# A change to a kernel

A Trainium2 kernel in raw Bass. Each change is traced through the code before it is run; then its result is given, and at the end why.

## The inputs

The reference program's inputs, by name, type and shape:

~~~text
x: float32 [3125, 256]
src: int32 [103125]
dst: int32 [103125]
edge_attr_8: float32 [103125, 8]
edge_weight: float32 [103125]
L0_gnn_Wq: float32 [256, 256]
L0_gnn_Wk: float32 [256, 256]
L0_gnn_Wv: float32 [256, 256]
L0_gnn_Wo: float32 [256, 256]
L0_ffn_router_w1: float32 [256, 128]
L0_ffn_router_b1: float32 [128]
L0_ffn_router_w2: float32 [128, 6]
L0_ffn_router_b2: float32 [6]
L0_ffn_expert_w1: float32 [6, 256, 256]
L0_ffn_expert_b1: float32 [6, 256]
L0_ffn_expert_w2: float32 [6, 256, 256]
L0_ffn_expert_b2: float32 [6, 256]
L0_ffn_expert_w3: float32 [6, 256, 256]
L0_ffn_expert_b3: float32 [6, 256]
L1_gnn_weight: float32 [256, 256]
L1_gnn_attn_l: float32 [4, 64]
L1_gnn_attn_r: float32 [4, 64]
L1_ffn_Wr: float32 [256, 8]
L1_ffn_br: float32 [8]
L1_ffn_W1: float32 [8, 256, 256]
L1_ffn_b1: float32 [8, 256]
L1_ffn_g1: float32 [8, 256]
L1_ffn_be1: float32 [8, 256]
L1_ffn_m1: float32 [8, 256]
L1_ffn_v1: float32 [8, 256]
L1_ffn_W2: float32 [8, 256, 256]
L1_ffn_b2: float32 [8, 256]
L1_ffn_g2: float32 [8, 256]
L1_ffn_be2: float32 [8, 256]
L1_ffn_m2: float32 [8, 256]
L1_ffn_v2: float32 [8, 256]
L1_ffn_Wo: float32 [8, 256, 256]
L1_ffn_bo: float32 [8, 256]
L2_gnn_W: float32 [2, 128, 256]
L2_gnn_b: float32 [2, 128]
L2_gnn_a: float32 [2, 256]
L2_ffn_weight: float32 [256, 256]
L2_ffn_bias: float32 [256]
L3_gnn_W: float32 [256, 256]
L3_gnn_b: float32 [256]
L3_ffn_gamma: float32 [256]
L3_ffn_beta: float32 [256]
L3_ffn_Wr: float32 [256, 8]
L3_ffn_br: float32 [8]
L3_ffn_W1: float32 [8, 256, 512]
L3_ffn_b1: float32 [8, 512]
L3_ffn_W2: float32 [8, 512, 256]
L3_ffn_b2: float32 [8, 256]
~~~

## The kernel

This version passes the check below. Parts that the changes do not touch are left out, as marked.

~~~python
import concourse.bass as bass
from concourse import mybir
from contextlib import ExitStack
fp32 = mybir.dt.float32
i32 = mybir.dt.int32
bf16 = mybir.dt.bfloat16
ALU = mybir.AluOpType
ACT = mybir.ActivationFunctionType
AX = mybir.AxisListType
P = 128
N = 3125
F = 256
# ... lines 13 to 22 left out
    def sb(self, name, shape, dt=fp32):
        return self.ctx.enter_context(self.nc.sbuf_tensor(f"{self.name}_{name}", shape, dt))
# ... lines 25 to 38 left out
def fold_dots(dve, w, bias, dotv, dots, prod, nout):
    at = nout
    for v, (_, heads) in zip(dotv, dots):
        for of in [w[:, k, :] for k in range(2)] + ([bias] if bias is not None else []):
            dve.tensor_tensor(prod[:], of[:, 0:F], v[:], ALU.mult)
            dve.drain()
            dve.tensor_reduce(of[:, at:at + heads], prod[:].rearrange("p (h d) -> p h d", h=heads), AX.X, ALU.add)
# ... lines 46 to 49 left out
        def sb(part, shape):
            return ctx.enter_context(nc.sbuf_tensor(f"{name}_{part}", shape, fp32))
# ... lines 52 to 64 left out
def projection_phase(nc, name, ident_dram, a_dram, w_drams, out_drams, res_dram=None, bias_dram=None,
# ... lines 66 to 71 left out
    with ExitStack() as ctx:
# ... lines 73 to 113 left out
        def tiles_of(g):
            return slice(g * GROUP, (g + 1) * GROUP)
        with nc.Block() as block:
            @block.sync
            def _(sp):
# ... lines 119 to 136 left out
                for to, of in ahead:
                    sp.dma_start(to, of, allow_slow_non_contiguous=True).then_inc(ahead_loaded, 16)
# ... lines 139 to 159 left out
            def _(act):
                def read_numbers(g, i0, i1):
                    for i, (v, n0, n1) in list(enumerate(parts))[i0:i1]:
                        act.wait_ge(number_made, g * len(parts) + i + 1)
                        act.activation(numbers[:, v, g * GROUP * P + n0:g * GROUP * P + n1], p_number[:, 0:n1 - n0],
                                       ACT.Identity, bias=bias[:, nout + v:nout + v + 1]).then_inc(number_read, 1)
# ... lines 166 to 172 left out
                for g in range(GROUPS):
# ... lines 174 to 176 left out
                    act.activation(xT[g % 2][:].rearrange("p t k n -> p (t k n)"), tp[:, 0:2 * GROUP * P],
                                   ACT.Copy).then_inc(xT_ready, 1)
# ... lines 179 to 231 left out
            def _(dve):
# ... lines 233 to 244 left out
                def scale(g):
# ... lines 246 to 277 left out
                def prepare(g):
                    if not normalize:
                        measure(g)
                    scale(g)
# ... lines 282 to 288 left out
                for g in range(GROUPS):
# ... lines 290 to 295 left out
                    if g + 2 < GROUPS:
                        scale(g + 2)
# ... lines 298 to 300 left out
MIX = 4
def dense_moe_phase(nc, name, ident_dram, left, right, x_dram, nodes, router, w1, hidden_act, w2, w3, b3, beside,
# ... lines 303 to 312 left out
    with ExitStack() as ctx:
# ... lines 314 to 325 left out
        score = s.sb("score", [P, TILES, MIX])
# ... lines 327 to 382 left out
        def tiles_of(g):
            return slice(g * GROUP, (g + 1) * GROUP)
# ... lines 385 to 388 left out
        with nc.Block() as block:
            @block.sync
            def _(sp):
                sp.dma_start(nodes[:, tiles_of(0), :], rows(x_dram, 0, GROUP * P)).then_inc(row_loaded[0], 16)
                for to, of in loads:
                    sp.dma_start(to, of, allow_slow_non_contiguous=True).then_inc(const_loaded, 16)
                for to, of in by_feature:
                    sp.dma_start(to[:], of, allow_slow_non_contiguous=True).then_inc(features_loaded, 16)
                for e in range(Ex):
                    for to, of in ((wa, w1), (wb, w2), (wc, w3)):
                        sp.dma_start(to[:, e], of[e].rearrange("(k p) n -> p k n", p=P)).then_inc(weights_loaded[e], 16)
# ... lines 400 to 403 left out
                for to, of in ahead.loads:
                    sp.dma_start(to, of, allow_slow_non_contiguous=True).then_inc(ahead_loaded, 16)
# ... lines 406 to 412 left out
            def _(act):
# ... lines 414 to 416 left out
                def copy_turned(i):
                    act.wait_ge(turned, i + 1)
                    act.activation(all_xT[:, :, i * P:(i + 1) * P], turned_in(i).rearrange("p (k n) -> p k n", k=2),
                                   ACT.Copy).then_inc(xT_ready, 1)
                def exponentials(g):
                    act.wait_ge(shifted, g + 1)
                    act.activation(ex[:], z2[:], ACT.Exp).then_inc(exp_ready, 1)
                def hidden(g, e, layer):
                    j = HID * g + made(e, layer, 0) - MB
                    for t0, t1 in halves:
                        for m in range(MB):
                            act.wait_ge(hidden_product, j + 1)
                            act.activation((h1, h2)[layer][:, m, t0 * P:t1 * P], pA[:, j % 4, 0:(t1 - t0) * P],
                                           hidden_act[layer][0], bias=hb[layer][:, e, m:m + 1],
                                           scale=hs[layer][:, e, m:m + 1]).then_inc(hidden_ready, 1)
                            j += 1
                act.wait_ge(mix_shifted, 1)
                act.activation(alpha[:], score[:], ACT.Exp).then_inc(mix_ready, 1)
# ... lines 435 to 456 left out
            def _(pe):
# ... lines 458 to 474 left out
                def products(g, e, layer):
                    w = (wa, wb)[layer]
                    j = HID * g + made(e, layer, 0) - MB
                    for h, (t0, t1) in enumerate(halves):
                        if layer:
                            pe.wait_ge(hidden_ready, HID * g + made(e, 0, h))
                        for m in range(MB):
# ... lines 482 to 485 left out
                            for k in range(2):
                                of = h1[:, k, t0 * P:t1 * P] if layer else \
                                    all_xT[:, k, (g * GROUP + t0) * P:(g * GROUP + t1) * P]
                                last = nc.tensor.matmul(pA[:, j % 4, 0:(t1 - t0) * P], w[:, e, k, m * P:(m + 1) * P], of,
# ... lines 490 to 537 left out
            def _(dve):
# ... lines 539 to 623 left out
                dve.tensor_tensor(score[:], left[:, :, F:F + MIX], right[:, :, F + MIX:F + 2 * MIX], ALU.add)
                dve.drain()
                dve.scalar_tensor_tensor(score[:], score[:], 0.01, score[:], ALU.mult, ALU.max)
                dve.drain()
                dve.tensor_reduce(mix_top[:], score[:], AX.X, ALU.max)
                dve.drain()
                dve.tensor_tensor(score[:], score[:], by_tile(mix_top[:]), ALU.subtract).then_inc(mix_shifted, 1)
# ... lines 631 to 661 left out
def sparse_moe_phase(nc, name, ident_dram, before_dram, x_dram, out_dram, sorted_dram, router, gate, w1, act_1, b1,
# ... lines 663 to 675 left out
    with ExitStack() as ctx:
# ... lines 677 to 718 left out
        prior = s.sb("prior", [P, Ex, Ex])
# ... lines 720 to 723 left out
        over_all = s.sb("over", [P, GROUP, Ex, Ex])
# ... lines 725 to 829 left out
        def tiles_of(g):
            return slice(g * GROUP, (g + 1) * GROUP)
        def of_part(i):
            return slice(*parts[i])
# ... lines 834 to 857 left out
        with nc.Block() as block:
            @block.sync
            def _(sp):
# ... lines 861 to 870 left out
                for to, of in consts:
                    sp.dma_start(to, of, allow_slow_non_contiguous=True).then_inc(const_loaded, 16)
# ... lines 873 to 877 left out
                for to, of in weights:
                    sp.dma_start(to, of, allow_slow_non_contiguous=True).then_inc(weights_loaded, 16)
# ... lines 880 to 961 left out
            def _(act):
# ... lines 963 to 965 left out
                def exponentials(g):
                    for i in range(exps):
                        act.wait_ge(shifted, exps * g + i + 1)
                        act.activation(ex_all[:, 0:size(g)], z2_all[:, 0:size(g)], ACT.Exp).then_inc(exp_ready, 1)
                for step in range(PARTS + 1):
# ... lines 971 to 977 left out
                    if step < PARTS:
# ... lines 979 to 981 left out
                        act.activation(all_xT[:, :, 0:n * P].rearrange("p k (t n) -> p t k n", n=P),
                                       pX[:, 0:2 * n * P].rearrange("p (t k n) -> p t k n", k=2, n=P),
                                       ACT.Copy).then_inc(xT_ready, 1)
# ... lines 985 to 1119 left out
            def _(dve):
                def norm(g):
# ... lines 1122 to 1124 left out
                    for i in range(norms):
                        of = x if i == 0 else xn
                        for t in range(n):
                            dve.bn_stats(stats[:, t, :], of[:, at + t, 0:F])
# ... lines 1129 to 1135 left out
                        for t in range(n):
                            last = dve.tensor_scalar(xn[:, at + t, 0:F], of[:, at + t, 0:F], mv[:, t, 0:1],
# ... lines 1138 to 1148 left out
                def choose(g):
# ... lines 1150 to 1152 left out
                    over, same, numbered = (v[:, 0:n] for v in (over_all, same_all, numbered_all))
# ... lines 1154 to 1159 left out
                    for i in range(exps):
# ... lines 1161 to 1163 left out
                        if i == exps - 1:
                            zj = z.rearrange("p t (a e) -> p t a e", a=1).to_broadcast(pairs)
                            ze = z.rearrange("p t (e a) -> p t e a", a=1).to_broadcast(pairs)
                            dve.tensor_tensor(over, zj, ze, ALU.is_gt)
# ... lines 1168 to 1172 left out
                            dve.tensor_tensor(over, over, same, ALU.add)
                            dve.drain()
                            dve.tensor_reduce(both, over, AX.X, ALU.add)
# ... lines 1176 to 1350 left out
    def sb(name, shape):
        return ctx.enter_context(nc.sbuf_tensor(f"ffn0_{name}", shape, fp32))
# ... lines 1353 to 1382 left out
R = 8
SETS = 4
SLOTS = 64
MAIN = SLOTS // R
# ... lines 1387 to 1391 left out
HEADS = 8
HD = F // HEADS
MSG = HEADS * (HD + 1)
STATE = MSG + HEADS
EDGE = 1 + HEADS
BIG = 1e30
SCALE = float(HD) ** 0.5
ALL_BODIES = TILES * MAIN + 2 * SETS + SETS
def find_edges(nc, s, perm, edges_dram, edges, pen):
# ... lines 1401 to 1410 left out
    def compute(dve, g):
# ... lines 1412 to 1415 left out
        mine = slice(g * GROUP, (g + 1) * GROUP)
# ... lines 1417 to 1429 left out
def sorted_queries(scratch):
    return scratch[:].rearrange("p s b k -> p (s b k)")[:, 0:TILES * MSG].rearrange("p (t d) -> p t d", d=MSG)
def front_phase(nc, name, a, ends_dram, keys_dram, order_dram, perm, counts, natural, place, main_bodies, edges, kv_dram,
                q_dram, scratch, plan):
    with ExitStack() as ctx:
        s = Scope(nc, ctx, name)
        before = s.sb("before", [P, P])
# ... lines 1437 to 1459 left out
        past = scratch[:].rearrange("p s b k -> p (s b k)")[:, TILES * MSG:TILES * MSG + HALF_BODIES * TILES]\
# ... lines 1461 to 1472 left out
        record = s.sb("record", [P, TILES, 4 + MSG], i32)
        record_q = record[:].bitcast(fp32)[:, :, 4:4 + MSG]
# ... lines 1475 to 1492 left out
        og = [s.sb(f"og{v}", [P, GROUP, 2 * MSG]) for v in range(2)]
# ... lines 1494 to 1529 left out
        def tiles_of(g):
            return slice(g * GROUP, (g + 1) * GROUP)
        with nc.Block() as block:
            @block.sync
            def _(sp):
# ... lines 1535 to 1550 left out
                sp.dma_start(q, sorted_rows[:, :, 4:4 + MSG].bitcast(fp32)).then_inc(q_loaded, 16)
                sp.wait_ge(q_loaded, 16)
            @block.gpsimd
            def _(pool):
# ... lines 1555 to 1561 left out
                for v in range(2):
                    pool.memset(og[v][:].rearrange("p t (h d) -> p (t h) d", d=HD + 1)[:, :, HD], 1.0)
                pool.memset(record_q.rearrange("p t (h d) -> p t h d", d=HD + 1)[:, :, :, HD], 1.0)
# ... lines 1565 to 1587 left out
            def _(act):
# ... lines 1589 to 1591 left out
                def normalize(g):
# ... lines 1593 to 1595 left out
                    for t in range(GROUP):
                        last = act.activation(xn[g % 2][:, t, :], rows_in[g % 2][:, t, :], ACT.Identity,
                                              bias=moved[g % 2][:, t:t + 1], scale=rstd[g % 2][:, t:t + 1])
                    last.then_inc(xn_ready, 1)
                def copy_turned(g):
# ... lines 1601 to 1603 left out
                    act.activation(xT[g % 2][:].rearrange("p t k n -> p (t k n)"), tp[:, 0:2 * GROUP * P],
                                   ACT.Copy).then_inc(xT_ready, 1)
                def take(g, t):
# ... lines 1607 to 1610 left out
                    to = og[g % 2][:, t, :].rearrange("p (h d) -> p h d", d=HD + 1)
                    act.activation(to[:, :, 0:HD], po[at % 2][:, 0:2 * F].rearrange("p (h d) -> p h d", d=HD), ACT.Copy)
                    act.activation(record_q[:, at, :].rearrange("p (h d) -> p h d", d=HD + 1)[:, :, 0:HD],
                                   po[at % 2][:, 2 * F:3 * F].rearrange("p (h d) -> p h d", d=HD),
                                   ACT.Copy).then_inc(tile_out, 1)
# ... lines 1616 to 1687 left out
            def _(dve):
# ... lines 1689 to 1696 left out
                def scale(g):
# ... lines 1698 to 1704 left out
                def plan_bodies():
# ... lines 1706 to 1713 left out
                    for b in range(2):
                        mine = slice(b * HALF_BODIES, (b + 1) * HALF_BODIES)
# ... lines 1716 to 1740 left out
                for g in range(GROUPS):
# ... lines 1742 to 1747 left out
                    if g < GROUPS - 1:
                        scale(g)
                        measure(g + 1)
                for g in range(GROUPS):
                    if g == 3:
                        scale(GROUPS - 1)
# ... lines 1754 to 1784 left out
                dve.wait_ge(prefix_ready, 1)
                dve.tensor_copy(total[:], p_count[:, BUCKETS:2 * BUCKETS])
                dve.drain()
                dve.tensor_tensor_scan(summed[:], onesf[:], total[:], 0.0, ALU.mult, ALU.add)
                dve.drain()
                dve.scalar_tensor_tensor(offset[:], summed[:], -1.0, total[:], ALU.add, ALU.subtract)
                dve.drain()
                dve.tensor_tensor(offset[:], offset[:], p_count[:, 0:BUCKETS], ALU.add)
                dve.drain()
                for g in range(GROUPS):
                    of = run[:, :, tiles_of(g)]
                    dve.tensor_tensor(of, of, offset[:].rearrange("p (b a) -> p b a", a=1).to_broadcast([P, BUCKETS, GROUP]),
                                      ALU.add)
                    dve.drain()
                    dve.tensor_tensor(of, of, hot[:, :, tiles_of(g)], ALU.mult)
                    dve.drain()
                    dve.tensor_reduce(rankf[:, tiles_of(g)], of.rearrange("p b k -> p k b"), AX.X, ALU.add)
                    dve.drain()
                    dve.tensor_copy(place[:, tiles_of(g)], rankf[:, tiles_of(g)])
                    dve.drain().then_inc(place_ready, 1)
                for k in range(3):
                    dve.tensor_copy(perm[:, TILES + k, NODE:NODE + 1], node[:, 0:1])
                    dve.tensor_copy(perm[:, TILES + k, START:TARGET], spare[:, k, START:TARGET])
                    dve.tensor_copy(perm[:, TILES + k, TARGET:TARGET + 1], node[:, TILES:TILES + 1])
                dve.tensor_scalar(rank[:], body[:, 0:TILES], float(P), None, ALU.mult)
                dve.drain()
                for g in range(GROUPS):
                    dve.tensor_tensor(below[:], summed[:].rearrange("p (a b) -> p a b", a=1).to_broadcast([P, GROUP, BUCKETS]),
                                      rank[:, tiles_of(g)].rearrange("p (t a) -> p t a", a=1)
                                      .to_broadcast([P, GROUP, BUCKETS]), ALU.is_le)
                    dve.drain()
                    dve.tensor_reduce(higher[:, tiles_of(g)], below[:], AX.X, ALU.add)
                    dve.drain()
                dve.tensor_scalar(higher[:], higher[:], -1.0, float(BUCKETS - 1 + R - 1), ALU.mult, ALU.add)
                dve.drain()
                dve.tensor_scalar(main_i[:], higher[:], float(R), None, ALU.max)
                dve.drain()
                dve.tensor_scalar(main_i[:], main_i[:], R.bit_length() - 1, None, ALU.logical_shift_right)
                dve.drain()
                dve.tensor_scalar(main_bodies[:], main_i[:], float(MAIN), None, ALU.min)
                dve.drain()
                plan_bodies()
                dve.wait_ge(perm_loaded, 16)
                dve.tensor_copy(degf[:], perm[:, 0:TILES, DEGREE])
                dve.drain().then_inc(degf_ready, 1)
                mark_unused(dve, 0)
                dve.wait_ge(degrees_turned, 1)
                dve.tensor_reduce(most[:], p_degrees, AX.X, ALU.max).then_inc(most_ready, 1)
                mark_unused(dve, 1)
                dve.memset(workf[:], float(R))
                dve.drain()
                dve.wait_ge(most_turned, 1)
                dve.tensor_scalar(workf[:, 0:TILES], p_most, float(R - 1), float(R), ALU.add, ALU.max)
                dve.drain()
                dve.tensor_copy(bodies[:], workf[:])
                dve.drain()
                dve.tensor_scalar(bodies[:], bodies[:], R.bit_length() - 1, None, ALU.logical_shift_right)
                dve.drain()
                table = counts[:].rearrange("p (k c) -> p k c", c=2)
                dve.tensor_scalar(table[:, :, N_EXTRA], bodies[:], float(MAIN), 0.0, ALU.subtract, ALU.max)
                dve.drain()
                dve.tensor_copy(workf[:], table[:, :, N_EXTRA])
                dve.drain()
                dve.tensor_tensor_scan(sumf[:], onesf[0:1, 0:ALL_TILES], workf[:], 0.0, ALU.mult, ALU.add)
                dve.drain()
                dve.tensor_tensor(sumf[:], sumf[:], workf[:], ALU.subtract)
                dve.drain()
                dve.tensor_copy(table[:, :, EXTRA_BASE], sumf[:])
                for g in range(2, GROUPS):
                    mark_unused(dve, g)
def attention_phase(nc, name, a, edges, kv_dram, scratch, plan, state_dram):
    with ExitStack() as ctx:
        s = Scope(nc, ctx, name)
        q = sorted_queries(scratch)
        first, piece_of, tile_of, groups = plan
        all_got = s.sb("got", [P, SETS, R, 2 * MSG])
        got = [all_got[:, k] for k in range(SETS)]
        index = [s.sb(f"index{k}", [P, R], i32) for k in range(SETS)]
        prod = [s.sb(f"prod{v}", [P, R, HEADS, HD + 1]) for v in range(2)]
        score = [s.sb(f"score{v}", [P, R + 1, HEADS]) for v in range(2)]
# ... lines 1865 to 1870 stand in the diff
        p_stage = [s.ps(f"p_stage{v}", [P, 512]) for v in range(2)]
        p_q = [p_stage[v][:, 0:MSG] for v in range(2)]
        p_bias = [p_stage[v][:, MSG:MSG + R * HEADS] for v in range(2)]
        p_index = [p_stage[v][:, MSG + R * HEADS:MSG + R * EDGE] for v in range(2)]
        p_weight = [s.ps(f"p_weight{v}", [P, 512]) for v in range(2)]
        const_loaded = s.sem("const_loaded")
        scaled_ready = s.sem("scaled_ready")
        sums_cleared = s.sem("sums_cleared")
        sp_waited = s.sem("sp_waited")
        pool_waited = s.sem("pool_waited")
        index_ready = [s.sem(f"index_ready{k}") for k in range(SETS)]
        gathered = [s.sem(f"gathered{k}") for k in range(SETS)]
        staged = [s.sem(f"staged{k}") for k in range(SETS)]
        biased = [s.sem(f"biased{k}") for k in range(SETS)]
        shifted = [s.sem(f"shifted{k}") for k in range(SETS)]
        weights_ready = [s.sem(f"weights_ready{k}") for k in range(SETS)]
        msg_ready = [s.sem(f"msg_ready{k}") for k in range(SETS)]
        fade_ready = [s.sem(f"fade_ready{k}") for k in range(SETS)]
        summed = [s.sem(f"summed{k}") for k in range(SETS)]
        out_ready = [s.sem(f"out_ready{k}") for k in range(SETS)]
        stored = [s.sem(f"stored{k}") for k in range(SETS)]
        edge = edges[:].bitcast(fp32).rearrange("p t s c -> p (t s) c")
        def group_count(eng):
            return eng.value_load(groups[0:1, 0:1], min_val=1, max_val=TILES * MAIN // SETS)
        def piece(eng, b):
            return eng.value_load(piece_of[0:1, bass.ds(b, 1)], min_val=0, max_val=TILES * MAIN - 1)
        def rounds(eng):
            return eng.Fori(1, group_count(eng) + 1)
        with nc.Block() as block:
            @block.sync
            def _(sp):
                sp.dma_start(ident[:], a["ident"]).then_inc(const_loaded, 16)
                with rounds(sp) as g:
                    for k in range(SETS):
                        t = sp.value_load(tile_of[0:1, bass.ds(g * SETS + (k - SETS), 1)], min_val=0, max_val=TILES)
                        sp.wait_ge(out_ready[k], g + 1)
                        sp.sem_inc(sp_waited, 1)
                        sp.wait_ge(stored[k - 1], g * 16 + (16 if k == 0 else 32))
                        sp.dma_start(state_dram[bass.ds(t * P, P), :], out[k][:]).then_inc(stored[k], 16)
                last_round = group_count(sp)
                for k in range(SETS):
                    sp.wait_ge(stored[k], last_round * 16 + 32)
                    sp.sem_inc(sp_waited, 1)
            @block.gpsimd
            def _(pool):
                for k in range(SETS):
                    pool.sem_inc(stored[k], 32)
                    pool.sem_inc(summed[k], 1)
                    if k < SETS - 1:
                        pool.sem_inc(out_ready[k], 1)
                def wait_apart(sem, value):
                    pool.wait_ge(sem, value)
                    pool.sem_inc(pool_waited, 1)
                with rounds(pool) as g:
                    for k in range(SETS):
                        wait_apart(index_ready[k], g)
                        wait_apart(summed[k], g)
                        for r in range(R):
                            pool.indirect_dma_start(out=got[k][:, r, :], out_offset=None, in_=kv_dram,
                                                    in_offset=rows_at(index[k][:, r:r + 1])).then_inc(gathered[k], 16)
            @block.scalar
            def _(act):
                def find_index(k):
                    act.activation(index[k][:], p_index[k % 2], ACT.Copy).then_inc(index_ready[k], 1)
# ... lines 1935 to 1940 stand in the diff
                    act.activation(index[k][:], edge[:, bass.ds(piece(act, k) * R, R), 0], ACT.Copy).then_inc(index_ready[k], 1)
                act.wait_ge(staged[0], 1)
                add_bias(0)
                act.wait_ge(sums_cleared, 1)
                with rounds(act) as g:
                    for k in range(SETS):
                        b, v, after = g * SETS + (k - SETS), k % 2, (k + 1) % SETS
# ... lines 1948 to 1956 stand in the diff
                        add_bias(after)
                act.wait_ge(summed[SETS - 1], group_count(act) + 1)
                keep_sums(SETS - 1)
            @block.tensor
            def _(pe):
                def stage(b, k):
                    at, ahead = piece(pe, b), piece(pe, b + SETS)
                    nc.tensor.matmul(p_q[k % 2], scaled[:], q[:, bass.ds(at // MAIN, 1), :].rearrange("p a d -> p (a d)"),
                                     start=True, stop=True)
                    nc.tensor.matmul(p_bias[k % 2], ident[:], edge[:, bass.ds(at * R, R), 1:EDGE], start=True, stop=True)
                    nc.tensor.matmul(p_index[k % 2], ident[:], edge[:, bass.ds(ahead * R, R), 0], start=True, stop=True)\
                        .then_inc(staged[k], 1)
                pe.wait_ge(const_loaded, 16)
                pe.wait_ge(scaled_ready, 1)
                for k in range(2):
                    stage(k, k)
                with rounds(pe) as g:
                    for k in range(SETS):
                        b = g * SETS + (k - SETS)
                        pe.wait_ge(msg_ready[k], g)
                        pe.wait_ge(out_ready[k], g)
                        for r in range(R):
                            nc.tensor.matmul(p_out[k][:, 0:MSG], ident[:], got[k][:, r, MSG:2 * MSG], start=(r == 0), stop=False)
                        pe.wait_ge(fade_ready[k], g)
                        nc.tensor.matmul(p_out[k][:, 0:MSG], ident[:], faded[k % 2][:], start=False, stop=True).then_inc(summed[k], 1)
                        pe.wait_ge(index_ready[k], g + 1)
                        stage(b + 2, (k + 2) % SETS)
            @block.vector
            def _(dve):
                def over(ap, shape, pattern, **kw):
                    return ap.rearrange(pattern, **kw).to_broadcast(shape)
                dve.memset(score[0][:, R, :], -BIG)
                dve.memset(p_out[SETS - 1][:], 0.0)
                dve.drain().then_inc(sums_cleared, 1)
                dve.wait_ge(const_loaded, 16)
                dve.tensor_scalar(scaled[:], ident[:], SCALE, None, ALU.mult).then_inc(scaled_ready, 1)
                with rounds(dve) as g:
                    for k in range(SETS):
                        v = k % 2
                        keys = got[k][:, :, 0:MSG].rearrange("p r (h d) -> p r h d", h=HEADS)[:, :, :, 0:HD]
# ... lines 1997 to 2003 stand in the diff
                        dve.drain()
                        dve.tensor_reduce(score[v][:, 0:R, :].rearrange("p r h -> p (r h)"),
                                          prod[v][:].rearrange("p r h d -> p (r h) d"), AX.X, ALU.add)
                        dve.drain()
                        dve.tensor_reduce(peak[k], score[v][:].rearrange("p r h -> p h r"), AX.X, ALU.max)
                        dve.drain()
                        dve.tensor_tensor(score[v][:], score[v][:], over(peak[k], [P, R + 1, HEADS], "p (a h) -> p a h", a=1),
                                          ALU.subtract).then_inc(shifted[k], 1)
# ... lines 2012 to 2022 stand in the diff
        record = s.sb("record", [P, 4], i32)
        own = s.sb("own", [P, MSG])
        state = s.sb("state", [P, STATE])
        edgef = s.sb("edgef", [P, 1])
        endf = s.sb("endf", [P, 1])
        edge = s.sb("edge", [P, 1], i32)
        taken = s.sb("taken", [P, 1])
        pen = s.sb("pen", [P, 1])
        one_edge = s.sb("one_edge", [P, EDGE], i32)
        row = s.sb("row", [P, 2 * MSG])
        prod = s.sb("prod", [P, MSG])
        score = s.sb("score", [P, 2, HEADS])
        top = s.sb("top", [P, HEADS])
        weight = s.sb("weight", [P, 2, HEADS])
        record_ready = s.sem("record_ready")
        own_loaded = s.sem("own_loaded")
        state_loaded = s.sem("state_loaded")
        edge_ready = s.sem("edge_ready")
        edge_loaded = s.sem("edge_loaded")
        row_loaded = s.sem("row_loaded")
        shifted = s.sem("shifted")
        weight_ready = s.sem("weight_ready")
        tile_done = s.sem("tile_done")
        stored = s.sem("stored")
        pool_waited = s.sem("pool_waited")
        def slots(eng, body):
            total = eng.value_load(counts[0:1, (ALL_TILES - 1) * 2 + EXTRA_BASE:(ALL_TILES - 1) * 2 + EXTRA_BASE + 1],
                                   min_val=0, max_val=E)
            with eng.If(total > 0):
                with eng.Fori(0, TILES) as t:
                    n = eng.value_load(counts[0:1, bass.ds(t * 2 + N_EXTRA, 1)], min_val=0, max_val=E)
                    base = eng.value_load(counts[0:1, bass.ds(t * 2 + EXTRA_BASE, 1)], min_val=0, max_val=E)
                    with eng.If(n > 0):
                        body(t, n, base)
        with nc.Block() as block:
            @block.gpsimd
            def _(pool):
                def tile(t, n, base):
                    pool.wait_ge(record_ready, t + 1)
                    pool.sem_inc(pool_waited, 1)
                    pool.indirect_dma_start(out=own[:], out_offset=None, in_=q_dram,
                                            in_offset=rows_at(record[:, NODE:NODE + 1])).then_inc(own_loaded, 16)
                    pool.dma_start(state[:], state_dram[bass.ds(t * P, P), :]).then_inc(state_loaded, 16)
                    with pool.Fori(0, n * R) as i:
                        at = base * R + i + 1
                        pool.wait_ge(edge_ready, at)
                        pool.sem_inc(pool_waited, 1)
                        pool.indirect_dma_start(out=one_edge[:], out_offset=None, in_=edges_dram,
                                                in_offset=rows_at(edge[:, 0:1])).then_inc(edge_loaded, 16)
                        pool.wait_ge(edge_loaded, at * 16)
                        pool.sem_inc(pool_waited, 1)
                        pool.indirect_dma_start(out=row[:], out_offset=None, in_=kv_dram,
                                                in_offset=rows_at(one_edge[:, 0:1])).then_inc(row_loaded, 16)
                    pool.wait_ge(tile_done, t + 1)
                    pool.sem_inc(pool_waited, 1)
                    pool.dma_start(state_dram[bass.ds(t * P, P), :], state[:]).then_inc(stored, 16)
                    pool.wait_ge(stored, t * 16 + 16)
                slots(pool, tile)
            @block.scalar
            def _(act):
                def tile(t, n, base):
                    with act.Fori(0, n * R) as i:
                        at = base * R + i + 1
                        act.wait_ge(shifted, at)
                        act.activation(weight[:].rearrange("p a h -> p (a h)"), score[:].rearrange("p a h -> p (a h)"),
                                       ACT.Exp).then_inc(weight_ready, 1)
                slots(act, tile)
            @block.vector
            def _(dve):
                sums = state[:, 0:MSG].rearrange("p (h d) -> p h d", h=HEADS)
                peak = state[:, MSG:STATE]
                def over(ap, n):
                    return ap.rearrange("p (h a) -> p h a", a=1).to_broadcast([P, HEADS, n])
                def tile(t, n, base):
                    dve.tensor_copy(record[:].rearrange("p (a c) -> p a c", a=1), perm[:, bass.ds(t, 1), :])
                    dve.drain().then_inc(record_ready, 1)
                    dve.tensor_copy(edgef[:], record[:, START:START + 1])
                    dve.drain()
                    dve.tensor_tensor(endf[:], edgef[:], record[:, DEGREE:DEGREE + 1], ALU.add)
                    dve.drain()
# ... lines 2103 to 2106 left out
                    with dve.Fori(0, n * R) as i:
                        at = base * R + i + 1
# ... lines 2109 to 2115 left out
                        dve.scalar_tensor_tensor(prod[:], row[:, 0:MSG], SCALE, own[:], ALU.mult, ALU.mult)
                        dve.drain()
                        dve.tensor_reduce(score[:, 0, :], prod[:].rearrange("p (h d) -> p h d", h=HEADS)[:, :, 0:HD], AX.X,
                                          ALU.add)
                        dve.drain()
                        dve.tensor_tensor(score[:, 0, :], score[:, 0, :], one_edge[:].bitcast(fp32)[:, 1:EDGE], ALU.add)
                        dve.drain()
                        dve.tensor_scalar(score[:, 0, :], score[:, 0, :], taken[:, 0:1], pen[:, 0:1], ALU.mult, ALU.add)
                        dve.drain()
                        dve.tensor_tensor(top[:], score[:, 0, :], peak, ALU.max)
                        dve.drain()
                        dve.tensor_tensor(score[:, 0, :], score[:, 0, :], top[:], ALU.subtract)
                        dve.tensor_tensor(score[:, 1, :], peak, top[:], ALU.subtract)
# ... lines 2129 to 2131 left out
                        dve.tensor_tensor(sums, sums, over(weight[:, 1, :], HD + 1), ALU.mult)
                        dve.tensor_tensor(prod[:].rearrange("p (h d) -> p h d", h=HEADS),
                                          row[:, MSG:2 * MSG].rearrange("p (h d) -> p h d", h=HEADS),
                                          over(weight[:, 0, :], HD + 1), ALU.mult)
# ... lines 2136 to 2140 left out
def own_rows(nc, s, loaded, state_dram, place, natural):
# ... lines 2142 to 2148 left out
    def normalize(dve, g, to, ready):
# ... lines 2150 to 2152 left out
        sums = raw[:, g * GROUP:(g + 1) * GROUP, 0:MSG].rearrange("p t (h d) -> p t h d", h=HEADS)
        dve.reciprocal(inv[:], sums[:, :, :, HD])
# ... lines 2155 to 2158 left out
        dve.tensor_tensor(to[:].rearrange("p t (h d) -> p t h d", h=HEADS), sums[:, :, :, 0:HD],
                          inv[:].rearrange("p t (h a) -> p t h a", a=1).to_broadcast([P, GROUP, HEADS, HD]), ALU.mult)
# ... lines 2161 to 2170 left out
def find_slots(nc, s, natural, links_dram, slots, cell_at, cell_of):
# ... lines 2172 to 2177 left out
    late = slice(DENSE, TILES)
# ... lines 2179 to 2188 left out
    real = slice(0, DENSE)
# ... lines 2190 to 2276 left out
def table_phase(nc, name, a, slots, count_rows, weight_slabs, xt_dram, left, right_rows, beside):
    CHUNK = 8
    CHUNKS = P // CHUNK
    PAIRS = DENSE // 2
    BOTH = 2 * TILES
    HALF = CHUNK // 2
    WIDE = 2 * CHUNK
    RING = 3
# ... lines 2285 to 2288 left out
    with ExitStack() as ctx:
# ... lines 2290 to 2325 left out
        with nc.Block() as block:
            @block.sync
            def _(sp):
                sp.dma_start(ident[:], a["ident"]).then_inc(const_loaded, 16)
                for to, of in ((left_at, a["src"]), (right_at, a["dst"])):
                    sp.dma_start(to[:], of[0:NP, :].rearrange("(k p) a -> p (k a)", p=P),
# ... lines 2332 to 2359 left out
            def _(dve):
# ... lines 2361 to 2370 left out
                def build(i, v):
# ... lines 2372 to 2374 left out
                    for p, chunks in enumerate(portions):
                        n = chunks * CHUNK
                        at = slice(ends[p] * CHUNK - n, ends[p] * CHUNK)
# ... lines 2378 to 2389 left out
            def _(pe):
# ... lines 2391 to 2397 left out
                def sum_pairs(i, v):
                    turn_slots(i + 1, 1 - v)
                    for c in range(CHUNKS):
                        p = next(p for p in range(len(portions)) if ends[p] > c)
                        first, of = (c - ends[p] + portions[p]) * CHUNK, p % RING
# ... lines 2403 to 2405 left out
                        for r in range(CHUNK):
                            at = p_pair[c % 2][:, r // HALF, r % HALF * 2 * BOTH:(r % HALF + 1) * 2 * BOTH]
                            last = nc.tensor.matmul(at, hot[of][:, first + r, :], spread[of][:, first + r, :], start=True, stop=True)
# ... lines 2409 to 2419 left out
            def _(act):
                def read(i, v):
                    act.wait_ge(slab_stored, i * 16 + 16)
                    for c in range(CHUNKS):
                        act.wait_ge(pairs_summed, i * CHUNKS + (c + (MADE + 1)))
                        at = slice(c * CHUNK, (c + 1) * CHUNK)
                        of = p_pair[c % 2][:, :, 0:HALF * 2 * BOTH].rearrange("p b (r n) -> p n b r", r=HALF)
                        act.activation(count_slab[:, :, at].rearrange("p n (b r) -> p n b r", b=2), of[:, 0:BOTH], ACT.Copy)
                        act.activation(weight_slab[v][:, :, at].rearrange("p n (b r) -> p n b r", b=2),
                                       of[:, BOTH:2 * BOTH], ACT.Copy).then_inc(pairs_read, 1)
                    act.wait_ge(row_stored, i * 16 + 16)
                    for t in range(TURNS):
                        act.wait_ge(row_turned, i * TURNS + (t + 1))
                        b0, b1 = t * CHUNK, min(t * CHUNK + CHUNK, BOTH)
                        act.activation(count_row[:, b0 * P:b1 * P], p_turn[t % 2][:, 0:(b1 - b0) * P], ACT.Copy)\
# ... lines 2435 to 2437 left out
def spill_phase(nc, name, perm, counts, src_dram, weight_dram, count_table, weight_table):
    with ExitStack() as ctx:
# ... lines 2440 to 2473 left out
        with nc.Block() as block:
            @block.gpsimd
            def _(pool):
                def tile(t, n, base):
                    with pool.Fori(0, n * R) as i:
                        at = base * R + i + 1
# ... lines 2480 to 2497 left out
            def _(dve):
                def tile(t, n, base):
# ... lines 2500 to 2514 left out
                    with dve.Fori(0, n * R) as i:
                        at = base * R + i + 1
# ... lines 2517 to 2537 left out
def edge_phase(nc, name, h, number, cells_of, nodes):
    HEADS = 2
    HD = F // HEADS
    C = HD + 1
# ... lines 2542 to 2546 left out
    with ExitStack() as ctx:
# ... lines 2548 to 2550 left out
        value = s.sb("value", [P, BLOCKS * HEADS, HD])
# ... lines 2552 to 2554 left out
        fade = s.sb("fade", [P, TILES, HEADS])
# ... lines 2556 to 2559 left out
        low = s.sb("low", [P, BLOCKS * HEADS * HD])
        zero_set = s.sem("zero_set")
        fade_ready = s.sem("fade_ready")
# ... lines 2563 to 2573 left out
        with nc.Block() as block:
# ... lines 2575 to 2583 left out
            def _(act):
                act.activation(fade[:], h[:, :, F + HEADS:F + 2 * HEADS], ACT.Exp, scale=-0.2).then_inc(fade_ready, 1)
                act.wait_ge(rows_ready, 1)
                for n, (b0, b1) in enumerate(passes):
                    w = (b1 - b0) * P
                    with act.Fori(0, GROUPS) as g:
                        for k in range(GROUP):
# ... lines 2591 to 2593 left out
                            for v in range(HEADS):
                                act.wait_ge(exps_used, (g * GROUP + (n * TILES + k)) * HEADS + (v + 1))
                                act.activation(steep[v][:, 0:w], number[:, v, b0 * P:b1 * P], ACT.Exp, scale=-0.8,
                                               bias=minus[:, bass.ds(g * GROUP + k, 1), v]).then_inc(exps_ready, 1)
                    act.wait_ge(low_ready, n + 1)
                    act.activation(low[:, 0:(b1 - b0) * F], low[:, 0:(b1 - b0) * F], ACT.Exp).then_inc(low_exp, 1)
            @block.tensor
            def _(pe):
                pe.wait_ge(zero_set, 1)
                pe.wait_ge(rows_ready, 1)
                for n, (b0, b1) in enumerate(passes):
# ... lines 2605 to 2609 left out
                    with pe.Fori(0, GROUPS) as g:
                        for k in range(GROUP):
                            for v in range(HEADS):
                                pe.wait_ge(edge_ready, (g * GROUP + (n * TILES + k)) * HEADS + (v + 1))
                                of = edge[v]
                                for b in range(b1 - b0):
# ... lines 2616 to 2618 left out
                                    last = nc.tensor.matmul(p_sum[:, to:to + C], of[:, b * P:(b + 1) * P],
# ... lines 2620 to 2626 left out
            def _(dve):
                dve.tensor_scalar(minus[:], h[:, :, F + HEADS:F + 2 * HEADS], -0.8, None, ALU.mult)
                dve.wait_ge(fade_ready, 1)
                dve.tensor_scalar(fade[:], fade[:], CAP, None, ALU.min)
                dve.drain()
                def fade_rows(t0):
                    group = bass.ds(t0, GROUP)
                    dve.tensor_tensor(hs[:, group, :, 0:HD], h[:, group, 0:F].rearrange("p t (h d) -> p t h d", h=HEADS),
                                      fade[:, group, :].rearrange("p t (h a) -> p t h a", a=1)
                                      .to_broadcast([P, GROUP, HEADS, HD]), ALU.mult)
# ... lines 2637 to 2647 left out
                dve.tensor_copy(hs[:, :, :, HD], fade[:])
                fade_rows(0)
                dve.drain().then_inc(rows_ready, 1)
                for n, (b0, b1) in enumerate(passes):
# ... lines 2652 to 2669 left out
                    for u0, u1, of in parts(HD, C):
                        dve.tensor_copy(inv[:, u0:u1].rearrange("p (u a) -> p u a", a=1), of)
# ... lines 2672 to 2678 left out
                    for u0, u1, of in parts(0, HD):
                        dve.tensor_tensor(value[:, u0:u1, :], of,
                                          inv[:, u0:u1].rearrange("p (u a) -> p u a", a=1).to_broadcast([P, u1 - u0, HD]),
                                          ALU.mult)
                    dve.drain().then_inc(sums_read, 1)
                    dve.tensor_scalar(low[:, 0:units * HD], vf, 0.0, None, ALU.min).then_inc(low_ready, 1)
# ... lines 2685 to 2687 left out
                    dve.scalar_tensor_tensor(xf, low[:, 0:units * HD].rearrange("p (b d) -> p b d", d=F), -1.0, xf, ALU.add, ALU.add)
                    dve.drain()
def build_program(nc, a, out):
# ... lines 2691 to 2693 left out
    order = dram("order", (NP, 4 + MSG), i32)
    kv, q = dram("kv", (NP, 2 * MSG)), dram("q", (NP, MSG))
# ... lines 2696 to 2703 left out
    with nc.sbuf_tensor("perm", [P, ALL_TILES, 4], i32) as perm, \
# ... lines 2705 to 2708 left out
        with nc.sbuf_tensor("edges", [P, TILES, SLOTS, EDGE], i32) as edges, \
                nc.sbuf_tensor("scratch", [P, 3, BUCKETS, TILES], fp32) as scratch, \
                nc.sbuf_tensor("first", [P, ALL_BODIES], fp32) as first, \
# ... lines 2712 to 2718 left out
        overflow_phase(nc, "over", perm, counts, a["edges"], kv, q, state)
# ... lines 2720 to 2795 left out
~~~

## The check

Each version is built for the chip and then run in the instruction-level simulator with its race detector on. The run must end, and the outputs must be finite and agree with the reference within bounds. A version can fail by a data race, a semaphore race, a deadlock, NaN or inf, wrong values, a read of memory that it has not written, or a refusal by the build. The simulator fills memory that was never written with NaN and refuses most reads of bytes that still belong to an earlier tile.

## Change 1, to the kernel above

~~~diff
--- before.py
+++ after.py
@@ -1865,6 +1865,7 @@
         out = [s.sb(f"out{k}", [P, STATE]) for k in range(SETS)]
         peak = [out[k][:, MSG:STATE] for k in range(SETS)]
         faded = [s.sb(f"faded{v}", [P, MSG]) for v in range(2)]
+        keep = [s.sb(f"keep{v}", [P, HEADS]) for v in range(2)]
         ident = s.sb("ident", [P, P])
         scaled = s.sb("scaled", [P, P])
         p_out = [s.ps(f"p_out{k}", [P, 512]) for k in range(SETS)]
@@ -1935,6 +1936,12 @@
                 def add_bias(k):
                     act.activation(prod[k % 2][:, :, :, HD], p_bias[k % 2].rearrange("p (r h) -> p r h", h=HEADS), ACT.Copy)\
                         .then_inc(biased[k], 1)
+                def fade(k):
+                    for h in range(HEADS):
+                        of = slice(h * (HD + 1), (h + 1) * (HD + 1))
+                        last = act.activation(faded[k % 2][:, of], out[k - 1][:, of], ACT.Identity,
+                                              scale=keep[k % 2][:, h:h + 1])
+                    last.then_inc(fade_ready[k], 1)
                 def keep_sums(k):
                     act.activation(out[k][:, 0:MSG], p_out[k][:, 0:MSG], ACT.Copy).then_inc(out_ready[k % SETS], 1)
                 for k in range(SETS):
@@ -1948,9 +1955,12 @@
                         act.wait_ge(shifted[k], g)
                         act.activation(p_weight[v][:, 0:(R + 1) * HEADS], score[v][:].rearrange("p r h -> p (r h)"), ACT.Exp)\
                             .then_inc(weights_ready[k], 1)
+                        act.activation(keep[v][:], score[v][:, R, :], ACT.Exp)
                         find_index(k)
                         act.wait_ge(summed[k - 1], g if k == 0 else g + 1)
                         keep_sums(k - 1)
+                        act.wait_ge(out_ready[k - 1], g if k == 0 else g + 1)
+                        fade(k)
                         act.wait_ge(stored[after], g * 16 + (16 if k < SETS - 1 else 32))
                         act.activation(score[1 - v][:, R, :], peak[k], ACT.Identity, bias=first[:, bass.ds(b + 1, 1)])
                         act.wait_ge(staged[after], g if k < SETS - 1 else g + 1)
@@ -1997,7 +2007,6 @@
                         values = got[k][:, :, MSG:2 * MSG].rearrange("p r (h d) -> p r h d", h=HEADS)
                         mine = over(p_q[v], [P, R, HEADS, HD + 1], "p (a h d) -> p a h d", a=1, h=HEADS)
                         weights = p_weight[v][:, 0:R * HEADS]
-                        keep = p_weight[v][:, R * HEADS:(R + 1) * HEADS]
                         dve.wait_ge(gathered[k], g * (16 * R))
                         dve.wait_ge(biased[k], g)
                         dve.tensor_tensor(prod[v][:, :, :, 0:HD], keys, mine[:, :, :, 0:HD], ALU.mult)
@@ -2012,11 +2021,6 @@
                         dve.wait_ge(weights_ready[k], g)
                         dve.tensor_tensor(values, values, over(weights, [P, R, HEADS, HD + 1], "p (r h a) -> p r h a", h=HEADS, a=1),
                                           ALU.mult).then_inc(msg_ready[k], 1)
-                        dve.wait_ge(out_ready[k - 1], g if k == 0 else g + 1)
-                        dve.tensor_tensor(faded[v][:].rearrange("p (h d) -> p h d", h=HEADS),
-                                          out[k - 1][:, 0:MSG].rearrange("p (h d) -> p h d", h=HEADS),
-                                          over(keep, [P, HEADS, HD + 1], "p (h a) -> p h a", a=1), ALU.mult)\
-                            .then_inc(fade_ready[k], 1)
 def overflow_phase(nc, name, perm, counts, edges_dram, kv_dram, q_dram, state_dram):
     with ExitStack() as ctx:
         s = Scope(nc, ctx, name)
~~~

### Trace

1. The diff, in order.
 - `keep = [s.sb(f"keep{v}", [P, HEADS]) ...]`: two new fp32 SBUF tensors, 8 columns each, 64 bytes per partition together.
 - New ScalarE helper `fade(k)`: eight Identity activations from `out[k - 1]` to `faded[k % 2]`, scale `keep[k % 2][:, h:h + 1]`; the last one increments `fade_ready[k]`.
 - In the ScalarE loop: a second Exp, `score[v][:, R, :]` to `keep[v]`; after `keep_sums(k - 1)`, a wait on `out_ready[k - 1]` and the call `fade(k)`.
 - In the VectorE loop: the PSUM view `keep` of `p_weight[v]` is removed, as are the `out_ready[k - 1]` wait and the multiply that made `faded[v]` and incremented `fade_ready[k]`.

2. Shapes and legality. HD = 32 and MSG = 8 * 33 = 264. `of` runs over 0:33, 33:66, up to 231:264, so eight calls cover exactly the 264 columns that PE reads in `faded[k % 2][:]`. The old multiply also broadcast one factor over HD + 1 = 33 columns per head, so the product is the same. A `[P, 1]` fp32 scale operand is an accepted ScalarE form: the Trainium skill's ScalarE page gives func(scale * in + bias) with per-partition pointers. All operands are SBUF fp32. For k = 0, `out[-1]` is `out[3]`, as in the removed line. The growth of 64 bytes is small, and the full total cannot be formed from the printed lines.

3. Names. `fade` reads the `keep` list of the enclosing function, and nothing assigns `keep` inside `act`. With the VectorE local gone, no VectorE line still uses `keep`. `weights` keeps its view `p_weight[v][:, 0:R * HEADS]`, and ScalarE still writes all 72 columns.

4. Is `keep[v]` complete when `fade(k)` reads it as a scale? The order on ScalarE is: Exp to `p_weight`, Exp to `keep[v]`, `find_index(k)`, wait on `summed[k - 1]`, `keep_sums(k - 1)`, wait on `out_ready[k - 1]`, fade. The VectorE page warns that a ScalarE accumulator used as the next operation's scale is read stale without a semaphore, so the wait must really cover this.
 Counts of `out_ready`: gpsimd gives 1 to sets 0, 1 and 2, none to set 3. At g = 1, k = 0, `keep_sums(-1)` increments `out_ready[3]` to 1 and the wait is for g = 1. At g = 1, k = 1, set 0 stands at 1 + 1 = 2 and the wait is for 2. At g = 5, k = 3, set 2 has 1 + 5 = 6 and the wait is for 6. At the last round G, k = 0, set 3 has G and the wait is for G.
 Each wait therefore needs the increment of the `keep_sums` immediately before it. That completes the RAW of `out[k - 1][:, 0:MSG]`. The `keep` Exp stands two activations earlier on the same queue. The PSUM page calls the ScalarE queue strict FIFO, and the semaphore rule says an engine-attached update fires on completion. An increment on the last of several ScalarE writes also stands for the earlier ones in `normalize(g)` of `front_phase`. The read is behind a completed later instruction, so it is not stale.

5. Can another increment satisfy that wait early? `out_ready[k - 1]` has only two sources: the single gpsimd increment and `keep_sums`. The targets equal the full sum of both, so no different subset meets them. The final `keep_sums(SETS - 1)` comes after the loop, behind every such wait on ScalarE. No semaphore race follows.

6. Is the new read of `score[v][:, R, :]` safe? Its writer is VectorE's in-place subtract, which increments `shifted[k]`, and ScalarE waits `shifted[k]` at g before both Exps. The hazard is afterwards: `weights_ready[k]` fires on the first Exp, so VectorE may proceed while the second still reads.
 The next writers of row R of `score[v]` are ScalarE's own Identity at iteration k + 1 and VectorE's subtract at k + 2. VectorE reaches k + 2 only through `dve.wait_ge(biased[k], g)` for that set, and `add_bias` for it is issued on ScalarE at iteration k + 1, later than the `keep` Exp of iteration k. Between the two, VectorE works on `score[1 - v]`. At the wrap, k = 3 of round g precedes k = 1 of round g + 1, whose bias is posted at k = 0 of g + 1: the same distance. The release is `biased`, not `weights_ready`, and it covers the read.

7. WAR on `faded[v]`. PE reads `faded[k % 2]` in the matmul that increments `summed[k]`. At k, the slot was last read for set k - 2. Before fading, ScalarE has passed the wait on `summed[k - 1]`, and PE matmuls complete in program order by the TensorE page, so set k - 2 is done. Check g = 1, k = 0: `summed[3]` is 1 from gpsimd and no earlier reader exists. g = 1, k = 2: `summed[1]` >= 2 requires PE's set 1 matmul, which follows set 0's. g = 2, k = 0: `summed[3]` >= 2 lies past set 2 of round 1. Closed by `act.wait_ge(summed[k - 1], g if k == 0 else g + 1)`.

8. RAW on `faded[v]` and WAR on `keep[v]`. PE waits `fade_ready[k]` at g; one increment per round comes from the eighth activation, and FIFO order covers the other seven. `keep[v]` is rewritten at k + 2 behind `shifted` of that set, which needs `biased`, issued by ScalarE after `fade(k)`. Ordered.

9. What else did the removed VectorE wait protect? After it VectorE went to iteration k + 1. It now starts there sooner, but its `biased[k + 1]` wait is met by `add_bias(after)` at the end of ScalarE's iteration k, after `keep_sums(k - 1)`. Writes of `peak[k + 1]` into `out[k + 1]` are behind that same increment and so behind `stored[after]`. `prod[1 - v]` reuse stays within VectorE and `biased`. The old `keep` read of `p_weight[v]` is gone; the remaining `weights` read finishes before the later `shifted` increment that admits ScalarE's rewrite.

10. `out[k - 1]` afterwards: ScalarE alone rewrites columns 0:MSG, one round later on its own queue and past the unchanged `stored` waits. The store DMA and `fade` both only read. Columns MSG:STATE, which hold the peak, are untouched by `fade`.

11. Could moving the fade to ScalarE close a cycle? ScalarE at k waits `summed[k - 1]`, which needs PE's `fade_ready[k - 1]` (issued by ScalarE one iteration before) and `msg_ready[k - 1]` (VectorE, needing `weights_ready[k - 1]`, also earlier). PE's `index_ready[k]` >= g + 1 comes from `find_index(k)`, ahead of the new wait. ScalarE's `staged[after]` wait at k is served by `stage` in PE iteration k - 1, which needs `index_ready[k - 1]` from a past ScalarE iteration. First trip, k = 0: `summed[3]` is 1, `out_ready[3]` becomes 1, `fade_ready[0]` becomes 1, PE's `out_ready[0]` >= 1 holds already, and `staged[1]` comes from the two initial stages. Every dependency points backwards, so there is no cycle.

12. Values on the first trip. `p_out[3]` is cleared before `sums_cleared`, and row R of `score[0]` starts at -BIG, so `out[3]` is 0 and `keep` is an Exp of a very large negative number, which was already computed into `p_weight` before. The product is 0, finite. Exp error is that of the same ScalarE function. No unwritten bytes are read.

13. Weighing. The riskiest access is the `keep` scale read in `fade`, closed by `act.wait_ge(out_ready[k - 1], g if k == 0 else g + 1)`; next is the late read of score row R, closed by `biased`. No fault stands, so the forecast is a pass. The residual doubts are how strictly the detector views same-queue order and the SBUF total.

Verdict before the run: it passes the check (chance of passing: 90 in 100).

### Result

The version passed the check. It also gave the right result on a Trainium2 chip.

## Why change 1 passed

A near version failed with a data race:

~~~text
RaceCondition: Single-core race (core 0)
READ(gnn0_p_weight0) without proper synchronization with prior op WRITE(gnn0_p_weight0) which is Activation instruction #101, but this READ is only synchronized with Activation instructions through #100.
Prior Instruction I-1505 : ACT Activation wait:S[gnn0_shifted0]>=R[Activation_Activation___fori_1499_i_snap_1502] out=[dt.float32@gnn0_p_weight0_set:[[512, 128], [1, 72]]] in=[dt.float32@gnn0_score0_set:[[72, 128], [1, 72]], 0, 1, 0] func=ActivationFunctionType.Exp  update:S[gnn0_weights_ready0]++1
[cut]
~~~

From that version to this one:

~~~diff
--- before.py
+++ after.py
@@ -1956,5 +1956,5 @@
                         act.activation(p_weight[v][:, 0:(R + 1) * HEADS], score[v][:].rearrange("p r h -> p (r h)"), ACT.Exp)\
                             .then_inc(weights_ready[k], 1)
-                        act.activation(keep[v][:], p_weight[v][:, R * HEADS:(R + 1) * HEADS], ACT.Copy)
+                        act.activation(keep[v][:], score[v][:, R, :], ACT.Exp)
                         find_index(k)
                         act.wait_ge(summed[k - 1], g if k == 0 else g + 1)
~~~

The easiest place to break was the new `keep[v]`, a ScalarE result that ScalarE itself needs again. The version computes it straight from the score row: `act.activation(keep[v][:], score[v][:, R, :], ACT.Exp)`. That input was finished by VectorE and is covered by the wait on `shifted[k]`, so this instruction depends on no ScalarE result still in flight.

The near version instead copied `p_weight[v][:, R * HEADS:(R + 1) * HEADS]`, written by the ScalarE Exp directly before it. The message names that pair: the READ of `gnn0_p_weight0` is synchronized only through Activation #100, while the WRITE is Activation #101, I-1505. The `update` on `weights_ready0` does not help, because ScalarE does not wait on it there.

The deciding rule comes from the message: program order on ScalarE does not make a result visible to the next ScalarE read; a wait on a completion or an explicit drain must stand between. The VectorE page agrees, with a ScalarE accumulator output read stale as the next operation's scale.

The later reads in `fade(k)`, of `keep[v]` and `out[k - 1]`, do have such a wait: `act.wait_ge(out_ready[k - 1], g if k == 0 else g + 1)`. It needs the increment of `keep_sums(k - 1)`, issued after the `keep` Exp. The row-R read is released to later writers through `biased`.

The trace in hindsight. Step 4 decided it, by counting `out_ready` and placing the `keep` Exp before the counted increment; step 6 closed the other new read. Step 9 is false in "Writes of `peak[k + 1]` into `out[k + 1]` are behind that same increment and so behind `stored[after]`" only if `add_bias(after)` preceded that wait; it follows it, so the words hold. The recounts agree: 8 slices of 33 make 264, and the `out_ready` targets 1, 2 and 6 equal the full sums. The pass settles the doubt of step 13 about the detector and the space total for the simulator; the right chip result is one observation. Only the space total of step 2 needed left-out lines. The trace did not set the input chosen for `keep` against a read of `p_weight`.

To carry over. When a value made by ScalarE is needed again by ScalarE, check that a wait that covers a ScalarE completion at or after the producer, or an explicit drain after the producer, stands before the read, or that the read is replaced by recomputing the value from inputs that another engine has signalled and ScalarE has waited for; the recomputed value, like `keep[v]` here, needs the same wait or drain before ScalarE reads it.
